# A change to a kernel

A Trainium2 kernel in raw Bass. Each change is traced through the code before it is run; then its result is given, and at the end why.

## The inputs

From the reference program:

~~~python
kernel_name = 'mk_adaln_ffn_d2_seqx_r8_3db213'
~~~

The reference program's inputs, by name, type and shape:

~~~text
x: float32 [128, 32, 256]
itok_B_0_7: int32 [128]
fside_8xS_0: float32 [8, 32]
itok_B_0_6: int32 [128]
L0_cond_weights: float32 [8, 32, 32]
L0_ffn_gate_w: float32 [8, 256]
L0_ffn_w1: float32 [8, 176, 256]
L0_ffn_w2: float32 [8, 256, 176]
L0_ffn_w3: float32 [8, 176, 256]
L0_ffn_sw1: float32 [352, 256]
L0_ffn_sw2: float32 [256, 352]
L0_ffn_sw3: float32 [352, 256]
L1_cond_W: float32 [256, 256]
L1_cond_A: float32 [8, 16, 256]
L1_cond_Bm: float32 [8, 256, 16]
L1_cond_scalings: float32 [8]
L1_ffn_w_gating: float32 [2, 256, 1024]
L1_ffn_w_linear: float32 [1024, 256]
~~~

## The kernel

This version passes the check below. Parts that the changes do not touch are left out, as marked.

~~~python
from contextlib import ExitStack
import numpy as np
import concourse.bass as bass
from concourse import mybir
F32 = mybir.dt.float32
F32R = mybir.dt.float32r
BF16 = mybir.dt.bfloat16
F8 = mybir.dt.float8e4
I32 = mybir.dt.int32
ALU = mybir.AluOpType
ACT = mybir.ActivationFunctionType
AX = mybir.AxisListType
P = 128
BATCH, CH, D = 128, 32, 256
TOK = BATCH * CH
TILES = TOK // P
GT = 4
GTOK = GT * P
GROUPS = TILES // GT
BPT = P // CH
E, INNER = 8, 176
SHARED = 2 * INNER
HALF = INNER // 2
SC = 118
SCH = [(0, SC), (SC, SC), (2 * SC, SHARED - 2 * SC)]
KC = D // P
HID = 1024
HC = HID // P
SLOT_TILES = 2 * TILES + E
PAIRS = SLOT_TILES // 2
QUADS = SLOT_TILES // 4
W_STEPS = QUADS - 2
TAIL = 2 * TILES
TROW = 34
C_ID, C_LOW, C_BLK, C_CH, C_N16, C_PART, C_DESC, C_EXCL, C_J = 0, 128, 256, 260, 261, 262, 264, 272, 336
C_PACK = C_J + SLOT_TILES
C_DUMP = C_PACK + SLOT_TILES
C_COLS = C_DUMP + E
FP8_MAX = 240.0
COND = ((0, 1), (2, 4))
def adaln_ffn(nc, ids, consts, table, x, gate, sw13, sw2, rw13, rw2, l1w, scal, wgate, wlin, out, slots_in, slots_out):
    x_t = x.rearrange("(g j p) f -> g p j f", j=GT, p=P)
    out_t = out.rearrange("(g j p) f -> g p j f", j=GT, p=P)
    sin_t = slots_in[0:SLOT_TILES * P].rearrange("(i j p) f -> i p j f", j=2, p=P)
# ... lines 45 to 47 left out
    with ctx:
        base = [(nc.sbuf_base + 63) // 64 * 64]
        def at(name, shape, dt, place=None):
            place = base if place is None else place
            size = int(np.prod(shape[1:])) * mybir.dt.size(dt)
            t = nc.alloc_sbuf_tensor_at(name, shape, dt, offset=place[0])
            place[0] += (size + 63) // 64 * 64
            return t
        def sem(name):
            return ctx.enter_context(nc.semaphore(name))
        def psum(name, shape, dt=F32):
            return ctx.enter_context(nc.psum_tensor(name, shape, dt))
        cst = at("cst", [P, C_COLS], F32)
# ... lines 61 to 66 left out
        amask = at("amask", [P, BATCH], F32)
# ... lines 68 to 76 left out
        xt = at("xt", [P, TILES, D], F32)
        ring_at = base[0]
# ... lines 79 to 102 left out
        wl8 = at("wl8", [P, HC, D], F8, pc)
        assert pc[0] <= top_at, (pc[0], top_at)
        pa = [ring_at]
        idi = at("idi", [P, 2, BATCH], I32, pa)
        idf = at("idf", [P, 2, BATCH], F32, pa)
        sel = at("sel", [P, TILES, BPT], F32, pa)
        subj = at("subj", [P, TILES], F32, pa)
        rowi = at("rowi", [P, TILES], I32, pa)
        wrow = at("wrow", [P, TILES, TROW], F32, pa)
        gatew = at("gatew", [P, KC, E], F32, pa)
        scl = at("scl", [P, 1], F32, pa)
        bd = at("bd", [P, GT, BPT, CH], F32, pa)
        xtr = at("xtr", [P, 2, GT, D], F32, pa)
        xtT = at("xtT", [P, GT, KC, P], F32, pa)
        routing_at = pa[0]
        swst = at("swst", [P, KC * 2 * SHARED], F32, pa)
        sw2st = at("sw2st", [SC, 3 * D], F32, pa)
        px = [pc[0]]
# ... lines 121 to 128 left out
        hidden_s = hidden("", ps_)
        assert ps_[0] <= routing_at, (ps_[0], routing_at)
        pl = [rings_at]
        hidden_late = hidden("_late", pl)
# ... lines 133 to 169 left out
        xm = at("xm", [P, 2, GT, D], F32, q)
# ... lines 171 to 179 left out
        act8 = at("act8", [P, HC, GTOK], F8, q)
        ob = at("ob", [P, GT, D], BF16, q)
        fin = at("fin", [P, 2, GT, D], F32, q)
        assert q[0] <= after_routed
        bank = [psum(f"bank{i}", [P, 512]) for i in range(8)]
        S = {}
        def s(name):
            if name not in S:
                S[name] = sem(name)
            return S[name]
        for name in ("ids_in const_in gate_in sw_in x_ready rows_ready zeroed c_link c_prep rowi_ready bd_ready "
                     "cond_done xt_ready T_done xtT_ready logit_psum logit_kept "
                     "m_sub m_exp r_ob r_rank r_link r_slots r_pads r_expert sw_hi sw_split scattered "
                     "xs_in xs_T xs_hi xs_split g_done u_done sil_ready h_ready hh_ready hs_split z_done z_added "
                     "rw_in rw_hi rw_split "
                     "xr_T xr_hi xr_split up_done silr_ready hr_ready hr_T hr_hi hr_split y_done y_kept "
                     "l1_in l1_hi l1_ready y_stored "
                     "comb_a comb_done xm_T xm_hi xm_split xa_done xa_m xa_hi xa_split H_done h8_ready "
                     "gate_done up2_done gel_ready ff1_ready act_ready act8_ready down_done ob_ready fin_ready").split():
            s(name)
        x_in = [sem(f"x_in{g}") for g in range(GROUPS)]
        w_in = [sem(f"w_in{g}") for g in range(GROUPS)]
        xt_kept = [sem(f"xt_kept{k}") for k in range(2)]
        xg_in = [sem(f"xg_in{k}") for k in range(2)]
        y_out = [sem(f"y_out{k}") for k in range(2)]
        yg_in = [sem(f"yg_in{k}") for k in range(2)]
        o_out = [sem(f"o_out{k}") for k in range(2)]
        ident = cst[:, C_ID:C_ID + P]
        block = ctx.enter_context(nc.Block())
        @block.sync
        def _(sp):
            sp.dma_start(cst[:, :], consts).then_inc(s("const_in"), 16)
            sp.dma_start(idi[:, :, :], ids.partition_broadcast(P)).then_inc(s("ids_in"), 16)
            for g in range(GROUPS):
                if g == 2:
                    sp.wait_ge(w_in[0], 16 * GT)
                sp.dma_start(xres[:, g * GT:(g + 1) * GT, :], x_t[g]).then_inc(x_in[g], 16)
                if g == 0:
                    sp.dma_start(gatew[:, :, :], gate).then_inc(s("gate_in"), 16)
                    sp.dma_start(scl[:, :], scal).then_inc(s("gate_in"), 16)
                if g == 2:
                    sp.dma_start(swst[:, :], sw13).then_inc(s("sw_in"), 16)
                    sp.dma_start(sw2st[:, :], sw2).then_inc(s("sw_in"), 16)
            for g in range(GROUPS):
                sp.wait_ge(x_in[g], 16)
                sp.sem_inc(s("x_ready"), 1)
            sp.wait_ge(s("c_prep"), 3)
            sp.dma_start(tail, zero[:, :].unsqueeze(1).broadcast_to([P, SLOT_TILES - TAIL, D])).then_inc(s("zeroed"), 16)
            with sp.Fori(0, GROUPS // 2) as half:
                for k in range(2):
                    i = half * 2 + k
                    sp.wait_ge(s("xt_ready"), i * GT + GT)
                    sp.dma_start(xt[:, bass.ds(i * GT, GT), :], xtr[:, k]).then_inc(xt_kept[k], 16)
            sp.wait_ge(xt_kept[0], 16 * GROUPS // 2)
            sp.dma_start(xs[:, :, :], xt[:, 0:GT, :]).then_inc(s("xs_in"), 16)
            sp.wait_ge(xt_kept[1], 16 * GROUPS // 2)
            sp.dma_start(w13raw[:, :, :].rearrange("p a f -> p (a f)"), rw13.rearrange("p a f -> p (a f)")).then_inc(s("rw_in"), 16)
            sp.dma_start(w2raw[:, :, :].rearrange("p a f -> p (a f)"), rw2.rearrange("p a f -> p (a f)")).then_inc(s("rw_in"), 16)
            with sp.Fori(1, GROUPS) as i:
                sp.wait_ge(s("xs_T"), i)
                sp.dma_start(xs[:, :, :], xt[:, bass.ds(i * GT, GT), :]).then_inc(s("xs_in"), 16)
            sp.wait_ge(s("scattered"), 16 * (2 * TILES + E))
            sp.wait_ge(s("xs_in"), 16 * GROUPS)
            sp.dma_start(xg[:, 0], sin_t[0]).then_inc(xg_in[0], 16)
            sp.dma_start(xg[:, 1], sin_t[1]).then_inc(xg_in[1], 16)
            sp.dma_start(l1st[:, :, :], l1w).then_inc(s("l1_in"), 16)
            for k in range(2):
                sp.wait_ge(s("xr_T"), k + 1)
                sp.dma_start(xg[:, k], sin_t[k + 2]).then_inc(xg_in[k], 16)
            with sp.Fori(1, PAIRS // 2 - 1) as half:
                i = half * 2
                for k in range(2):
                    sp.wait_ge(s("xr_T"), i + k + 1)
                    sp.dma_start(xg[:, k], sin_t[bass.ds(i + k + 2, 1)].rearrange("a p j f -> p (a j) f")).then_inc(xg_in[k], 16)
                    sp.wait_ge(s("y_kept"), i + k - 1)
                    sp.dma_start(sout_t[bass.ds(i + k - 2, 1)].rearrange("a p j f -> p (a j) f"), yr[:, k].rearrange("p (j f) -> p j f", j=2)).then_inc(y_out[k], 16)
                for st, src, cols in ((wgst, wgate, KC * 2 * HID // W_STEPS), (wlst, wlin, HC * D // W_STEPS)):
                    sp.dma_start(st[:, bass.ds(half * cols - cols, cols)], src[:, bass.ds(half * cols - cols, cols)]
# ... lines 258 to 261 left out
            for k in range(2):
                sp.wait_ge(y_out[k], 16 * PAIRS // 2)
            sp.sem_inc(s("y_stored"), 1)
            with sp.Fori(0, GROUPS // 2) as half:
                i = half * 2
                for k in range(2):
                    sp.wait_ge(s("fin_ready"), (i + k) * 2 + 2)
                    sp.dma_start(out_t[bass.ds(i + k, 1)].rearrange("a p j f -> p (a j) f"), fin[:, k]).then_inc(o_out[k], 16)
            for k in range(2):
                sp.wait_ge(o_out[k], 16 * GROUPS // 2)
        @block.gpsimd
        def _(pool):
            pool.memset(onesc[:, :], 1.0).then_inc(s("c_prep"), 1)
            pool.memset(onesb[:, :], 1.0).then_inc(s("c_prep"), 1)
            pool.memset(zero[:, :], 0.0).then_inc(s("c_prep"), 1)
            pool.wait_ge(s("rowi_ready"), 1)
            for g in range(GROUPS):
                for t in range(g * GT, (g + 1) * GT):
                    pool.indirect_dma_start(out=wrow[:, t, :], out_offset=None, in_=table,
                                            in_offset=bass.IndirectOffsetOnAxis(rowi[:, t:t + 1], 0)).then_inc(w_in[g], 16)
                if g >= 1:
                    pool.wait_ge(w_in[g - 1], 16 * GT)
                    pool.sem_inc(s("rows_ready"), 1)
            pool.wait_ge(w_in[GROUPS - 1], 16 * GT)
            pool.sem_inc(s("rows_ready"), 1)
            pool.wait_ge(s("r_slots"), 1)
            pool.wait_ge(s("zeroed"), 16)
            for k in range(2):
                pool.wait_ge(xt_kept[k], 16 * GROUPS // 2)
            for t in range(TILES):
                for k in range(2):
                    pool.indirect_dma_start(out=slots_in, out_offset=bass.IndirectOffsetOnAxis(slot[:, k, t:t + 1], 0),
                                            in_=xt[:, t, :], in_offset=None).then_inc(s("scattered"), 16)
            pool.wait_ge(s("r_pads"), 1)
            for e in range(E):
                pool.indirect_dma_start(out=slots_in, out_offset=bass.IndirectOffsetOnAxis(padi[:, e:e + 1], 0),
                                        in_=zero[:, :], in_offset=None).then_inc(s("scattered"), 16)
            pool.wait_ge(s("y_stored"), 1)
            def gather(g):
                if g >= 2:
                    pool.wait_ge(s("comb_done"), (g - 1) * GT)
                for j in range(GT):
                    for k, buf in enumerate((ga, gb)):
                        pool.indirect_dma_start(out=buf[:, g % 2, j, :], out_offset=None, in_=slots_out,
                                                in_offset=bass.IndirectOffsetOnAxis(slot[:, k, g * GT + j:g * GT + j + 1], 0)
                                                ).then_inc(yg_in[g % 2], 16)
            def final(g):
                for h in range(2):
                    pool.wait_ge(s("ob_ready"), g * 2 + h + 1)
                    if h == 0 and g >= 2:
                        pool.wait_ge(o_out[g % 2], 16 * (g // 2))
                    pool.tensor_tensor(fin[:, g % 2, 2 * h:2 * h + 2, :].rearrange("p a b -> p (a b)"),
                                       xm[:, g % 2, 2 * h:2 * h + 2, :].rearrange("p a b -> p (a b)"),
                                       ob[:, 2 * h:2 * h + 2, :].rearrange("p a b -> p (a b)"), ALU.add
                                       ).then_inc(s("fin_ready"), 1)
            gather(0)
            gather(1)
            for g in range(GROUPS):
                if g >= 1:
                    final(g - 1)
                if g + 2 < GROUPS:
                    gather(g + 2)
            final(GROUPS - 1)
        @block.scalar
        def _(act):
            def conditioned(i, k):
                if not isinstance(i, int) or i >= 2:
                    act.wait_ge(xt_kept[k], i * 8 - 8 * k)
                    act.wait_ge(s("T_done"), i * 2 - 2)
                for j in range(GT):
                    act.wait_ge(s("cond_done"), i * GT + j // 2 * 2 + 2)
                    act.activation(xtr[:, k, j, :], bank[COND[k][j // 2]][:, (j % 2) * D:(j % 2 + 1) * D], ACT.Identity,
                                   bias=wrow[:, bass.ds(i * GT + j, 1), CH:CH + 1].rearrange("p a b -> p (a b)")
                                   ).then_inc(s("xt_ready"), 1)
            conditioned(0, 0)
            conditioned(1, 1)
# ... lines 338 to 343 left out
            def shared_x_hi(i, first=False):
                act.wait_ge(s("xs_T"), i + 1)
                if not first:
                    act.wait_ge(s("u_done"), i * 3)
                for c in range(KC):
                    act.activation(xsh[:, c, :], bank[4 + c][:, :], ACT.Copy).then_inc(s("xs_hi"), 1)
            def shared_act(i, buffers=hidden_s, first=False):
                sil, hsf, hsh, _ = buffers
                for c, (_, rows) in enumerate(SCH):
                    b = c % 2
                    act.wait_ge(s("g_done"), i * 3 + c + 1)
                    if c >= 2:
                        act.wait_ge(s("h_ready"), i * 3 + c - 1)
                    act.activation(sil[0:rows, b, :], bank[b][0:rows, :], ACT.Silu).then_inc(s("sil_ready"), 1)
                    act.wait_ge(s("h_ready"), i * 3 + c + 1)
                    if c == 0 and not first:
                        act.wait_ge(s("z_done"), i * 2)
                    act.activation(hsh[0:rows, c, :], hsf[0:rows, b, :], ACT.Copy).then_inc(s("hh_ready"), 1)
            def routed_weight_hi(i):
                act.wait_ge(s("rw_in"), 32)
# ... lines 364 to 368 left out
            shared_x_hi(0, True)
            act.wait_ge(s("m_sub"), 1)
            act.activation(r2[:, :, :], r1[:, :, :], ACT.Exp).then_inc(s("m_exp"), 1)
            shared_act(0, first=True)
            shared_x_hi(1)
            routed_weight_hi(0)
            with act.Fori(1, GROUPS - 1) as i:
# ... lines 376 to 441 left out
            def ffn(g, first=False, last=False):
                for c in range(HC):
                    gelu(g, c, first)
                if not last:
                    x_hi(g + 1)
                down_out(g, 0, first)
                if not last:
                    xa_hi(g + 1)
                down_out(g, 1, first)
# ... lines 451 to 457 left out
        def _(dve):
            def stand(g, col):
                if not isinstance(g, int):
                    dve.tensor_copy(spare[:, col:col + 1], cst[:, 0:1])
            links = [0]
            def link(ins):
                links[0] += 1
                ins.then_inc(s("c_link"), 1)
                dve.wait_ge(s("c_link"), links[0])
            dve.wait_ge(s("ids_in"), 16)
            dve.wait_ge(s("const_in"), 16)
            link(dve.tensor_copy(idf[:, :, :], idi[:, :, :]))
            link(dve.tensor_tensor(sel[:, :, :], idf[:, 0, :].rearrange("p (t b) -> p t b", b=BPT),
                                   cst[:, C_BLK:C_BLK + BPT].unsqueeze(1).broadcast_to([P, TILES, BPT]), ALU.mult))
            link(dve.tensor_reduce(subj[:, :], sel[:, :, :], AX.X, ALU.add))
            dve.tensor_scalar(rowi[:, :], subj[:, :], float(CH), cst[:, C_CH:C_CH + 1], ALU.mult, ALU.add
                              ).then_inc(s("rowi_ready"), 1)
            dve.tensor_copy(lowb[:, :], cst[:, C_LOW:C_LOW + P])
            def block_diagonal(i):
                if isinstance(i, int) and i == 0:
                    dve.wait_ge(w_in[0], 16 * GT)
                else:
                    dve.wait_ge(s("rows_ready"), i + 1)
                    dve.wait_ge(s("cond_done"), i * GT)
                dve.tensor_tensor(
                    bd[:, :, :, :], wrow[:, bass.ds(i * GT, GT), 0:CH].unsqueeze(2).broadcast_to([P, GT, BPT, CH]),
                    cst[:, C_BLK:C_BLK + BPT].unsqueeze(1).unsqueeze(3).broadcast_to([P, GT, BPT, CH]), ALU.mult
                    ).then_inc(s("bd_ready"), 1)
            def keep_xT(i, first=False):
                if not first:
                    dve.wait_ge(s("logit_psum"), i)
                for h in range(2):
                    dve.wait_ge(s("T_done"), i * 2 + h + 1)
                    dve.tensor_copy(xtT[:, 2 * h:2 * h + 2].rearrange("p a b c -> p (a b c)"),
                                    bank[6 + h][:, :]).then_inc(s("xtT_ready"), 1)
            def keep_logits(i):
                dve.wait_ge(s("logit_psum"), i + 1)
                dve.tensor_copy(logit[:, bass.ds(i * GT, GT), :].rearrange("p a b -> p (a b)"),
                                bank[3][:, 0:GT * E]).then_inc(s("logit_kept"), 1)
            def keep_xT_logits(i):
                keep_xT(i)
                keep_logits(i - 1)
            block_diagonal(0)
            block_diagonal(1)
            dve.wait_ge(s("gate_in"), 32)
            dve.tensor_scalar(amask[:, :], idf[:, 1, :], cst[:, C_N16:C_N16 + 1], scl[:, 0:1], ALU.is_equal, ALU.mult)
            block_diagonal(2)
            keep_xT(0, True)
            dve.wait_ge(s("sw_in"), 32)
            dve.wait_ge(s("sw_hi"), 1)
            dve.tensor_tensor(sw13l[:, :, :].rearrange("p a b -> p (a b)"), swst[:, :],
# ... lines 509 to 512 left out
                block_diagonal(i + 2)
                keep_xT_logits(i)
            for i in range(GROUPS - 2, GROUPS):
                keep_xT_logits(i)
            keep_logits(GROUPS - 1)
            def shared_x_lo(i):
                for c in range(KC):
                    dve.wait_ge(s("xs_hi"), i * KC + c + 1)
                    dve.tensor_tensor(xsl[:, c, :], bank[4 + c][:, :], xsh[:, c, :].bitcast(F32),
                                      ALU.subtract).then_inc(s("xs_split"), 1)
            def shared_mul(i, chunks=range(3), buffers=hidden_s):
                sil, hsf, hsh, hsl = buffers
                for c in chunks:
                    rows, b = SCH[c][1], c % 2
                    dve.wait_ge(s("sil_ready"), i * 3 + c + 1)
                    dve.wait_ge(s("u_done"), i * 3 + c + 1)
                    dve.tensor_tensor(hsf[0:rows, b, :], sil[0:rows, b, :], bank[2 + b][0:rows, :],
                                      ALU.mult).then_inc(s("h_ready"), 1)
                    dve.wait_ge(s("hh_ready"), i * 3 + c + 1)
                    dve.tensor_tensor(hsl[0:rows, c, :], hsf[0:rows, b, :], hsh[0:rows, c, :].bitcast(F32),
                                      ALU.subtract).then_inc(s("hs_split"), 1)
            def add_shared(i):
                for h in range(2):
                    dve.wait_ge(s("z_done"), i * 2 + h + 1)
                    rows = xres[:, bass.ds(i * GT + 2 * h, 2), :].rearrange("p a b -> p (a b)")
                    dve.tensor_tensor(rows, rows, bank[6 + h][:, :], ALU.add).then_inc(s("z_added"), 1)
            def routed_weight_lo(i):
                dve.wait_ge(s("rw_hi"), i + 1)
# ... lines 541 to 545 left out
            def over_e(v):
                return v.unsqueeze(2).broadcast_to([P, TILES, E])
            desc = cst[:, C_DESC:C_DESC + E].unsqueeze(1).broadcast_to([P, TILES, E])
            dve.wait_ge(s("logit_kept"), GROUPS)
            link(dve.tensor_reduce(s1[:, :], logit[:, :, :], AX.X, ALU.max))
            dve.tensor_tensor(r1[:, :, :], logit[:, :, :], over_e(s1[:, :]), ALU.subtract).then_inc(s("m_sub"), 1)
            shared_x_lo(0)
            dve.wait_ge(s("m_exp"), 1)
            link(dve.tensor_reduce(s2[:, :], r2[:, :, :], AX.X, ALU.add))
            link(dve.reciprocal(s1[:, :], s2[:, :]))
# ... lines 556 to 648 left out
            def combine_a(g, k, j):
                dve.scalar_tensor_tensor(ga[:, k, j, :], ga[:, k, j, :], prob[:, 0, bass.ds(g * GT + j, 1)],
                                         xres[:, bass.ds(g * GT + j, 1), :].rearrange("p a b -> p (a b)"),
                                         ALU.mult, ALU.add).then_inc(s("comb_a"), 1)
            def combine_b(g, k, j):
                dve.wait_ge(s("comb_a"), g * GT + j + 1)
                dve.scalar_tensor_tensor(xm[:, k, j, :], gb[:, k, j, :], prob[:, 1, bass.ds(g * GT + j, 1)],
                                         ga[:, k, j, :], ALU.mult, ALU.add).then_inc(s("comb_done"), 1)
            def gathered(g, k):
                dve.wait_ge(yg_in[k], g * 64 + 128 - 64 * k)
            def x_lo(g):
                for c in range(KC):
                    dve.wait_ge(s("xm_hi"), g * KC + c + 1)
                    dve.tensor_tensor(xml[:, c, :], bank[4 + c][:, :], xmh[:, c, :].bitcast(F32),
                                      ALU.subtract).then_inc(s("xm_split"), 1)
            def xa_mask(g):
                nb = GT * BPT
                dve.wait_ge(s("xa_done"), g + 1)
                dve.tensor_tensor(xaf[:, :].rearrange("p (b c) -> p b c", b=nb), bank[4][:, :].rearrange("p (b c) -> p b c", b=nb),
                                  amask[:, bass.ds(g * nb, nb)].unsqueeze(2).broadcast_to([P, nb, CH]),
                                  ALU.mult).then_inc(s("xa_m"), 1)
            def xa_lo(g):
                dve.wait_ge(s("xa_hi"), g + 1)
# ... lines 672 to 678 left out
            def gated(g, c, first):
# ... lines 680 to 685 left out
                if c >= 1:
                    dve.wait_ge(s("act_ready"), g * HC + c)
                dve.tensor_tensor(actb[:, c % 4, :], gel[:, b, :], ff1[:, b, :], ALU.mult).then_inc(s("act_ready"), 1)
                if c >= 1:
                    to_act8(c - 1)
                if c == HC - 1:
                    dve.wait_ge(s("act_ready"), g * HC + HC)
                    stand(g, 0)
                    to_act8(c)
            def to_act8(c):
                dve.tensor_scalar(act8[:, c, :], actb[:, c % 4, :], FP8_MAX, -FP8_MAX, ALU.min, ALU.max,
                                  saturate=False).then_inc(s("act8_ready"), 1)
            dve.wait_ge(s("y_stored"), 1)
            shared_mul(GROUPS - 1, buffers=hidden_late)
            gathered(0, 0)
            for j in range(GT):
                combine_a(0, 0, j)
            for j in range(GT):
                combine_b(0, 0, j)
            add_shared(GROUPS - 1)
            x_lo(0)
            xa_mask(0)
            xa_lo(0)
            to_h8(0, 0)
            def ffn(g, k, first, last):
                if not last:
                    gathered(g + 1, 1 - k)
                    for j in range(GT):
                        combine_a(g + 1, 1 - k, j)
                for c in range(HC):
                    gated(g, c, first)
                    if last:
                        continue
                    if 1 <= c <= GT:
                        if not first and c % 2 == 1:
                            dve.wait_ge(s("fin_ready"), g * 2 - 1 + c // 2)
                        combine_b(g + 1, 1 - k, c - 1)
                if not last:
                    x_lo(g + 1)
                    xa_mask(g + 1)
                    xa_lo(g + 1)
                    to_h8(g + 1, 1 - k)
            ffn(0, 0, True, False)
            with dve.Fori(0, GROUPS // 2 - 1) as half:
                for k in range(2):
                    ffn(half * 2 + 1 + k, 1 - k, False, False)
            ffn(GROUPS - 1, 1, False, True)
        @block.tensor
        def _(pe):
            def stand(g, bk):
                if not isinstance(g, int):
                    pe.matmul(bank[bk][0:32, 0:2], onesc[:, 0:32], onesc[:, 0:2], start=True, stop=True)
            def three(dst, ah, al, bh, bl, first, last):
                pe.matmul(dst, al, bh, start=first, stop=False, skip_group_check=True)
                pe.matmul(dst, ah, bl, start=False, stop=False, skip_group_check=True)
                return pe.matmul(dst, ah, bh, start=False, stop=last, skip_group_check=True)
            def shared_T(i, first=False):
                pe.wait_ge(s("xs_in"), (i + 1) * 16)
                if not first:
                    pe.wait_ge(s("xs_split"), i * KC)
                for c in range(KC):
                    for j in range(GT):
                        ins = pe.transpose(bank[4 + c][:, j * P:(j + 1) * P], xs[:, j, c * P:(c + 1) * P], ident)
                ins.then_inc(s("xs_T"), 1)
            def condition(i, k):
                pe.wait_ge(s("bd_ready"), i + 1)
                pe.wait_ge(s("x_ready"), i + 1)
                if not isinstance(i, int) or i >= 2:
                    pe.wait_ge(s("xt_ready"), i * GT - GT)
                for j in range(GT):
                    pe.matmul(bank[COND[k][j // 2]][:, (j % 2) * D:(j % 2 + 1) * D], bd[:, j].rearrange("p a b -> p (a b)"),
                              xres[:, bass.ds(i * GT + j, 1), :].rearrange("p a b -> p (a b)"),
                              start=True, stop=True).then_inc(s("cond_done"), 1)
            def transpose_xt(i, k, first=False):
                for h in range(2):
                    pe.wait_ge(s("xt_ready"), i * GT + 2 * h + 2)
                    if not first:
                        pe.wait_ge(s("xtT_ready"), i * 2)
                    for j in range(2 * h, 2 * h + 2):
                        for c in range(KC):
                            col = ((j - 2 * h) * KC + c) * P
                            ins = pe.transpose(bank[6 + h][:, col:col + P], xtr[:, k, j, c * P:(c + 1) * P], ident)
                    ins.then_inc(s("T_done"), 1)
            def router(i, first=False):
                pe.wait_ge(s("gate_in"), 32)
                pe.wait_ge(s("xtT_ready"), i * 2 + 2)
                if not first:
                    pe.wait_ge(s("logit_kept"), i)
                for j in range(GT):
                    for c in range(KC):
                        ins = pe.matmul(bank[3][:, j * E:(j + 1) * E], xtT[:, j, c, :], gatew[:, c, :],
                                        start=(c == 0), stop=(c == KC - 1), skip_group_check=True)
                ins.then_inc(s("logit_psum"), 1)
            condition(0, 0)
# ... lines 780 to 789 left out
                    router(i - 1)
            condition(GROUPS - 1, 1)
            transpose_xt(GROUPS - 2, 0)
            router(GROUPS - 3)
            transpose_xt(GROUPS - 1, 1)
            router(GROUPS - 2)
            shared_T(0, True)
            router(GROUPS - 1)
            def ranks():
                pe.wait_ge(s("r_ob"), 1)
                pe.wait_ge(s("h_ready"), 2)
                hot = ohb[:, :, :].rearrange("p t e -> p (t e)")
                pe.matmul(bank[3][:, 0:TILES * E], lowb[:, :], hot, start=True, stop=False, skip_group_check=True)
                pe.wait_ge(s("c_prep"), 3)
                for d in range(1, TILES):
                    pe.matmul(bank[3][:, d * E:TILES * E], onesb[:, :], hot[:, 0:(TILES - d) * E],
                              start=False, stop=(d == TILES - 1), skip_group_check=True)
                pe.matmul(bank[3][:, TILES * E:TILES * E + E], onesb[:, :], cntb[:, :], start=False, stop=True,
                          skip_group_check=True).then_inc(s("r_rank"), 1)
            def shared_up(i, first=False):
                pe.wait_ge(s("xs_split"), (i + 1) * KC)
                for c, (r0, rows) in enumerate(SCH):
                    for bk, off, done in ((c % 2, 0, "g_done"), (2 + c % 2, SHARED, "u_done")):
                        if c >= 2 or not first:
                            pe.wait_ge(s("sil_ready" if bk < 2 else "h_ready"), i * 3 + (c - 1 if c >= 2 else 0))
                        for k in range(KC):
                            col = off + r0
                            ins = three(bank[bk][0:rows, :], sw13h[:, k, col:col + rows], sw13l[:, k, col:col + rows],
                                        xsh[:, k, :], xsl[:, k, :], k == 0, k == KC - 1)
                        ins.then_inc(s(done), 1)
            def shared_down(i, buffers=hidden_s, first=False):
                _, _, hsh, hsl = buffers
                if not first:
                    pe.wait_ge(s("z_added"), i * 2)
                for c, (_, rows) in enumerate(SCH):
                    pe.wait_ge(s("hs_split"), i * 3 + c + 1)
                    for j in range(GT):
                        ins = three(bank[6 + j // 2][:, (j % 2) * D:(j % 2 + 1) * D],
                                    hsh[0:rows, c, j * P:(j + 1) * P], hsl[0:rows, c, j * P:(j + 1) * P],
                                    sw2h[0:rows, c, :], sw2l[0:rows, c, :], c == 0 and j % 2 == 0, c == 2)
                        if c == 2 and j % 2 == 1:
                            ins.then_inc(s("z_done"), 1)
# ... lines 832 to 908 left out
            def mid_T(g, k, first=False):
                pe.wait_ge(s("comb_done"), (g + 1) * GT)
                if not first:
                    pe.wait_ge(s("h8_ready"), g * KC)
                for c in range(KC):
                    for j in range(GT):
                        ins = pe.transpose(bank[4 + c][:, j * P:(j + 1) * P], xm[:, k, j, c * P:(c + 1) * P], ident)
                ins.then_inc(s("xm_T"), 1)
            def adapters_down(g):
                pe.wait_ge(s("xm_split"), (g + 1) * KC)
                for c in range(KC):
                    ins = three(bank[4][:, :], l1h[:, 2, c * P:(c + 1) * P], l1l[:, 2, c * P:(c + 1) * P],
                                xmh[:, c, :], xml[:, c, :], c == 0, c == KC - 1)
                ins.then_inc(s("xa_done"), 1)
            def linear(g):
                for o in range(KC):
                    if o == 1:
                        pe.wait_ge(s("xa_m"), g + 1)
                    o_at = slice(o * P, (o + 1) * P)
                    for c in range(KC):
                        three(bank[5 - o][:, :], l1h[:, c, o_at], l1l[:, c, o_at], xmh[:, c, :], xml[:, c, :], c == 0, False)
                pe.wait_ge(s("xa_split"), g + 1)
                for o in range(KC):
                    o_at = slice(o * P, (o + 1) * P)
                    three(bank[5 - o][:, :], l1h[:, 3, o_at], l1l[:, 3, o_at], xah[:, :], xal[:, :], False, True
                          ).then_inc(s("H_done"), 1)
            def ffn_up(g, k, c, first):
# ... lines 936 to 938 left out
                if c >= 2 or not first:
                    pe.wait_ge(s("ff1_ready"), g * HC + c - 1)
                stand(g, b)
                for half, bk, done in ((0, b, "gate_done"), (1, 2 + b, "up2_done")):
# ... lines 943 to 946 left out
            def ffn_down(g, half, first):
                if not first:
                    pe.wait_ge(s("ob_ready"), g * 2)
                elif half == 0:
                    pe.wait_ge(s("z_added"), 2 * GROUPS)
                pe.wait_ge(s("act8_ready"), (g + 1) * HC)
                stand(g, 6 + half)
                for j in range(2 * half, 2 * half + 2):
                    for c in range(HC):
                        ins = pe.matmul(bank[6 + j // 2][:, (j % 2) * D:(j % 2 + 1) * D], act8[:, c, j * P:(j + 1) * P],
                                        wl8[:, c, :], start=(c == 0), stop=(c == HC - 1), skip_group_check=True)
                    if j % 2 == 1:
                        ins.then_inc(s("down_done"), 1)
            shared_up(GROUPS - 1)
            pe.wait_ge(s("y_kept"), PAIRS)
            shared_down(GROUPS - 1, hidden_late)
            pe.wait_ge(s("l1_ready"), 2)
            mid_T(0, 0, True)
            adapters_down(0)
            linear(0)
            def ffn(g, k, first=False, last=False):
                for c in range(HC):
                    ffn_up(g, k, c, first)
                if not last:
                    mid_T(g + 1, 1 - k)
                ffn_down(g, 0, first)
                if not last:
                    adapters_down(g + 1)
                    linear(g + 1)
                ffn_down(g, 1, first)
# ... lines 977 to 1000 left out
def kernel(x, itok_B_0_7, fside_8xS_0, itok_B_0_6, L0_cond_weights, L0_ffn_gate_w, L0_ffn_w1, L0_ffn_w2, L0_ffn_w3,
# ... lines 1002 to 1006 left out
    sw2 = np.zeros((3, SC, D), f)
    for c, (r0, rows) in enumerate(SCH):
        sw2[c, :rows] = L0_ffn_sw2.T[r0:r0 + rows]
    table = np.concatenate([L0_cond_weights.reshape(E * CH, CH), fside_8xS_0.reshape(E * CH, 1), np.zeros((E * CH, 1), f)], 1)
    l1w = np.stack([L1_cond_W.T[:P], L1_cond_W.T[P:],
                    np.concatenate([L1_cond_A.reshape(P, D).T[:P], L1_cond_A.reshape(P, D).T[P:]], 1),
                    L1_cond_Bm.transpose(0, 2, 1).reshape(P, D)], 1)
    ins = {
        "ids": np.stack([itok_B_0_7, itok_B_0_6]),
        "consts": _constants(),
        "table": table,
        "x": x.reshape(TOK, D),
# ... lines 1019 to 1030 left out
    for name, a in ins.items():
        a = np.ascontiguousarray(a)
        arrays[f"in_{name}"] = a
        args.append(nc.dram_tensor(f"in_{name}", a.shape, mybir.dt.from_np(a.dtype), kind="ExternalInput").ap())
    out = nc.dram_tensor("out_x", (TOK, D), F32, kind="ExternalOutput").ap()
    slots_in = nc.dram_tensor("slots_in", ((SLOT_TILES + E) * P, D), F32).ap()
    slots_out = nc.dram_tensor("slots_out", (SLOT_TILES * P, D), F32).ap()
# ... lines 1038 to 1041 left out
~~~

## The check

Each version is built for the chip and then run in the instruction-level simulator with its race detector on. The run must end, and the outputs must be finite and agree with the reference within bounds. A version can fail by a data race, a semaphore race, a deadlock, NaN or inf, wrong values, a read of memory that it has not written, or a refusal by the build. The simulator fills memory that was never written with NaN and refuses most reads of bytes that still belong to an earlier tile.

## Change 1, to the kernel above

~~~diff
--- before.py
+++ after.py
@@ -37,8 +37,8 @@
 C_DUMP = C_PACK + SLOT_TILES
 C_COLS = C_DUMP + E
 FP8_MAX = 240.0
-COND = ((0, 1), (2, 4))
-def adaln_ffn(nc, ids, consts, table, x, gate, sw13, sw2, rw13, rw2, l1w, scal, wgate, wlin, out, slots_in, slots_out):
+COND = ((0, 1), (2, 3))
+def adaln_ffn(nc, subjects, adapters, consts, table, x, gate, sw13, sw2, rw13, rw2, l1w, scal, wgate, wlin, out, slots_in, slots_out):
     x_t = x.rearrange("(g j p) f -> g p j f", j=GT, p=P)
     out_t = out.rearrange("(g j p) f -> g p j f", j=GT, p=P)
     sin_t = slots_in[0:SLOT_TILES * P].rearrange("(i j p) f -> i p j f", j=2, p=P)
@@ -103,10 +103,8 @@
         wl8 = at("wl8", [P, HC, D], F8, pc)
         assert pc[0] <= top_at, (pc[0], top_at)
         pa = [ring_at]
-        idi = at("idi", [P, 2, BATCH], I32, pa)
-        idf = at("idf", [P, 2, BATCH], F32, pa)
-        sel = at("sel", [P, TILES, BPT], F32, pa)
-        subj = at("subj", [P, TILES], F32, pa)
+        idi = at("idi", [P, BATCH], I32, pa)
+        subj = at("subj", [P, TILES], I32, pa)
         rowi = at("rowi", [P, TILES], I32, pa)
         wrow = at("wrow", [P, TILES, TROW], F32, pa)
         gatew = at("gatew", [P, KC, E], F32, pa)
@@ -114,6 +112,7 @@
         bd = at("bd", [P, GT, BPT, CH], F32, pa)
         xtr = at("xtr", [P, 2, GT, D], F32, pa)
         xtT = at("xtT", [P, GT, KC, P], F32, pa)
+        pa[0] = max(pa[0], ring_at + 4 * 10 * GTOK)
         routing_at = pa[0]
         swst = at("swst", [P, KC * 2 * SHARED], F32, pa)
         sw2st = at("sw2st", [SC, 3 * D], F32, pa)
@@ -187,7 +186,7 @@
             if name not in S:
                 S[name] = sem(name)
             return S[name]
-        for name in ("ids_in const_in gate_in sw_in x_ready rows_ready zeroed c_link c_prep rowi_ready bd_ready "
+        for name in ("ids_in subj_in const_in gate_in sw_in x_ready rows_ready zeroed c_link c_prep rowi_ready bd_ready "
                      "cond_done xt_ready T_done xtT_ready logit_psum logit_kept "
                      "m_sub m_exp r_ob r_rank r_link r_slots r_pads r_expert sw_hi sw_split scattered "
                      "xs_in xs_T xs_hi xs_split g_done u_done sil_ready h_ready hh_ready hs_split z_done z_added "
@@ -195,28 +194,31 @@
                      "xr_T xr_hi xr_split up_done silr_ready hr_ready hr_T hr_hi hr_split y_done y_kept "
                      "l1_in l1_hi l1_ready y_stored "
                      "comb_a comb_done xm_T xm_hi xm_split xa_done xa_m xa_hi xa_split H_done h8_ready "
-                     "gate_done up2_done gel_ready ff1_ready act_ready act8_ready down_done ob_ready fin_ready").split():
+                     "gate_done up2_done gel_ready ff1_ready act_ready act8_ready down_done ob_ready fin_ready last0 last1").split():
             s(name)
         x_in = [sem(f"x_in{g}") for g in range(GROUPS)]
         w_in = [sem(f"w_in{g}") for g in range(GROUPS)]
         xt_kept = [sem(f"xt_kept{k}") for k in range(2)]
         xg_in = [sem(f"xg_in{k}") for k in range(2)]
         y_out = [sem(f"y_out{k}") for k in range(2)]
+        first_in = [sem(f"first_in{j}") for j in range(GT)]
         yg_in = [sem(f"yg_in{k}") for k in range(2)]
         o_out = [sem(f"o_out{k}") for k in range(2)]
         ident = cst[:, C_ID:C_ID + P]
         block = ctx.enter_context(nc.Block())
         @block.sync
         def _(sp):
+            sp.dma_start(subj[:, :], subjects).then_inc(s("subj_in"), 16)
             sp.dma_start(cst[:, :], consts).then_inc(s("const_in"), 16)
-            sp.dma_start(idi[:, :, :], ids.partition_broadcast(P)).then_inc(s("ids_in"), 16)
             for g in range(GROUPS):
-                if g == 2:
+                if g == 1:
                     sp.wait_ge(w_in[0], 16 * GT)
                 sp.dma_start(xres[:, g * GT:(g + 1) * GT, :], x_t[g]).then_inc(x_in[g], 16)
                 if g == 0:
                     sp.dma_start(gatew[:, :, :], gate).then_inc(s("gate_in"), 16)
                     sp.dma_start(scl[:, :], scal).then_inc(s("gate_in"), 16)
+                if g == 1:
+                    sp.dma_start(idi[:, :], adapters.partition_broadcast(P)).then_inc(s("ids_in"), 16)
                 if g == 2:
                     sp.dma_start(swst[:, :], sw13).then_inc(s("sw_in"), 16)
                     sp.dma_start(sw2st[:, :], sw2).then_inc(s("sw_in"), 16)
@@ -225,14 +227,18 @@
                 sp.sem_inc(s("x_ready"), 1)
             sp.wait_ge(s("c_prep"), 3)
             sp.dma_start(tail, zero[:, :].unsqueeze(1).broadcast_to([P, SLOT_TILES - TAIL, D])).then_inc(s("zeroed"), 16)
-            with sp.Fori(0, GROUPS // 2) as half:
+            def keep_xt(i, k):
+                sp.wait_ge(s("xt_ready"), i * GT + GT)
+                sp.dma_start(xt[:, bass.ds(i * GT, GT), :], xtr[:, k]).then_inc(xt_kept[k], 16)
+            with sp.Fori(0, GROUPS // 2 - 1) as half:
                 for k in range(2):
-                    i = half * 2 + k
-                    sp.wait_ge(s("xt_ready"), i * GT + GT)
-                    sp.dma_start(xt[:, bass.ds(i * GT, GT), :], xtr[:, k]).then_inc(xt_kept[k], 16)
-            sp.wait_ge(xt_kept[0], 16 * GROUPS // 2)
+                    keep_xt(half * 2 + k, k)
+            sp.wait_ge(xt_kept[0], 16 * (GROUPS // 2 - 1))
             sp.dma_start(xs[:, :, :], xt[:, 0:GT, :]).then_inc(s("xs_in"), 16)
-            sp.wait_ge(xt_kept[1], 16 * GROUPS // 2)
+            for k in range(2):
+                keep_xt(GROUPS - 2 + k, k)
+            for k in range(2):
+                sp.wait_ge(xt_kept[k], 16 * GROUPS // 2)
             sp.dma_start(w13raw[:, :, :].rearrange("p a f -> p (a f)"), rw13.rearrange("p a f -> p (a f)")).then_inc(s("rw_in"), 16)
             sp.dma_start(w2raw[:, :, :].rearrange("p a f -> p (a f)"), rw2.rearrange("p a f -> p (a f)")).then_inc(s("rw_in"), 16)
             with sp.Fori(1, GROUPS) as i:
@@ -262,13 +268,18 @@
             for k in range(2):
                 sp.wait_ge(y_out[k], 16 * PAIRS // 2)
             sp.sem_inc(s("y_stored"), 1)
-            with sp.Fori(0, GROUPS // 2) as half:
+            with sp.Fori(0, GROUPS // 2 - 1) as half:
                 i = half * 2
                 for k in range(2):
                     sp.wait_ge(s("fin_ready"), (i + k) * 2 + 2)
                     sp.dma_start(out_t[bass.ds(i + k, 1)].rearrange("a p j f -> p (a j) f"), fin[:, k]).then_inc(o_out[k], 16)
-            for k in range(2):
-                sp.wait_ge(o_out[k], 16 * GROUPS // 2)
+            sp.wait_ge(s("fin_ready"), 2 * GROUPS - 2)
+            sp.dma_start(out_t[GROUPS - 2], fin[:, 0]).then_inc(o_out[0], 16)
+            for h, ready in ((0, "last0"), (1, "last1")):
+                sp.wait_ge(s(ready), 1)
+                sp.dma_start(out_t[GROUPS - 1][:, 2 * h:2 * h + 2, :], fin[:, 1, 2 * h:2 * h + 2, :]).then_inc(o_out[1], 16)
+            sp.wait_ge(o_out[0], 16 * GROUPS // 2)
+            sp.wait_ge(o_out[1], 16 * GROUPS // 2 + 16)
         @block.gpsimd
         def _(pool):
             pool.memset(onesc[:, :], 1.0).then_inc(s("c_prep"), 1)
@@ -304,7 +315,7 @@
                     for k, buf in enumerate((ga, gb)):
                         pool.indirect_dma_start(out=buf[:, g % 2, j, :], out_offset=None, in_=slots_out,
                                                 in_offset=bass.IndirectOffsetOnAxis(slot[:, k, g * GT + j:g * GT + j + 1], 0)
-                                                ).then_inc(yg_in[g % 2], 16)
+                                                ).then_inc(yg_in[g % 2] if g else first_in[j], 16)
             def final(g):
                 for h in range(2):
                     pool.wait_ge(s("ob_ready"), g * 2 + h + 1)
@@ -321,7 +332,6 @@
                     final(g - 1)
                 if g + 2 < GROUPS:
                     gather(g + 2)
-            final(GROUPS - 1)
         @block.scalar
         def _(act):
             def conditioned(i, k):
@@ -369,6 +379,8 @@
             shared_x_hi(0, True)
             act.wait_ge(s("m_sub"), 1)
             act.activation(r2[:, :, :], r1[:, :, :], ACT.Exp).then_inc(s("m_exp"), 1)
+            for k in range(2):
+                act.wait_ge(xt_kept[k], 16 * GROUPS // 2)
             shared_act(0, first=True)
             shared_x_hi(1)
             routed_weight_hi(0)
@@ -464,12 +476,8 @@
                 links[0] += 1
                 ins.then_inc(s("c_link"), 1)
                 dve.wait_ge(s("c_link"), links[0])
-            dve.wait_ge(s("ids_in"), 16)
+            dve.wait_ge(s("subj_in"), 16)
             dve.wait_ge(s("const_in"), 16)
-            link(dve.tensor_copy(idf[:, :, :], idi[:, :, :]))
-            link(dve.tensor_tensor(sel[:, :, :], idf[:, 0, :].rearrange("p (t b) -> p t b", b=BPT),
-                                   cst[:, C_BLK:C_BLK + BPT].unsqueeze(1).broadcast_to([P, TILES, BPT]), ALU.mult))
-            link(dve.tensor_reduce(subj[:, :], sel[:, :, :], AX.X, ALU.add))
             dve.tensor_scalar(rowi[:, :], subj[:, :], float(CH), cst[:, C_CH:C_CH + 1], ALU.mult, ALU.add
                               ).then_inc(s("rowi_ready"), 1)
             dve.tensor_copy(lowb[:, :], cst[:, C_LOW:C_LOW + P])
@@ -490,17 +498,18 @@
                     dve.wait_ge(s("T_done"), i * 2 + h + 1)
                     dve.tensor_copy(xtT[:, 2 * h:2 * h + 2].rearrange("p a b c -> p (a b c)"),
                                     bank[6 + h][:, :]).then_inc(s("xtT_ready"), 1)
-            def keep_logits(i):
+            def keep_logits(i, bk=5):
                 dve.wait_ge(s("logit_psum"), i + 1)
                 dve.tensor_copy(logit[:, bass.ds(i * GT, GT), :].rearrange("p a b -> p (a b)"),
-                                bank[3][:, 0:GT * E]).then_inc(s("logit_kept"), 1)
-            def keep_xT_logits(i):
+                                bank[bk][:, 0:GT * E]).then_inc(s("logit_kept"), 1)
+            def keep_xT_logits(i, bk=5):
                 keep_xT(i)
-                keep_logits(i - 1)
+                keep_logits(i - 1, bk)
             block_diagonal(0)
             block_diagonal(1)
             dve.wait_ge(s("gate_in"), 32)
-            dve.tensor_scalar(amask[:, :], idf[:, 1, :], cst[:, C_N16:C_N16 + 1], scl[:, 0:1], ALU.is_equal, ALU.mult)
+            dve.wait_ge(s("ids_in"), 16)
+            dve.tensor_scalar(amask[:, :], idi[:, :], cst[:, C_N16:C_N16 + 1], scl[:, 0:1], ALU.is_equal, ALU.mult)
             block_diagonal(2)
             keep_xT(0, True)
             dve.wait_ge(s("sw_in"), 32)
@@ -513,8 +522,7 @@
                 block_diagonal(i + 2)
                 keep_xT_logits(i)
             for i in range(GROUPS - 2, GROUPS):
-                keep_xT_logits(i)
-            keep_logits(GROUPS - 1)
+                keep_xT_logits(i, 1)
             def shared_x_lo(i):
                 for c in range(KC):
                     dve.wait_ge(s("xs_hi"), i * KC + c + 1)
@@ -546,10 +554,11 @@
             def over_e(v):
                 return v.unsqueeze(2).broadcast_to([P, TILES, E])
             desc = cst[:, C_DESC:C_DESC + E].unsqueeze(1).broadcast_to([P, TILES, E])
+            shared_x_lo(0)
+            keep_logits(GROUPS - 1, 1)
             dve.wait_ge(s("logit_kept"), GROUPS)
             link(dve.tensor_reduce(s1[:, :], logit[:, :, :], AX.X, ALU.max))
             dve.tensor_tensor(r1[:, :, :], logit[:, :, :], over_e(s1[:, :]), ALU.subtract).then_inc(s("m_sub"), 1)
-            shared_x_lo(0)
             dve.wait_ge(s("m_exp"), 1)
             link(dve.tensor_reduce(s2[:, :], r2[:, :, :], AX.X, ALU.add))
             link(dve.reciprocal(s1[:, :], s2[:, :]))
@@ -655,7 +664,7 @@
                 dve.scalar_tensor_tensor(xm[:, k, j, :], gb[:, k, j, :], prob[:, 1, bass.ds(g * GT + j, 1)],
                                          ga[:, k, j, :], ALU.mult, ALU.add).then_inc(s("comb_done"), 1)
             def gathered(g, k):
-                dve.wait_ge(yg_in[k], g * 64 + 128 - 64 * k)
+                dve.wait_ge(yg_in[k], g * 64 + 64 * k)
             def x_lo(g):
                 for c in range(KC):
                     dve.wait_ge(s("xm_hi"), g * KC + c + 1)
@@ -697,11 +706,12 @@
                                   saturate=False).then_inc(s("act8_ready"), 1)
             dve.wait_ge(s("y_stored"), 1)
             shared_mul(GROUPS - 1, buffers=hidden_late)
-            gathered(0, 0)
             for j in range(GT):
+                dve.wait_ge(first_in[j], 32)
                 combine_a(0, 0, j)
-            for j in range(GT):
-                combine_b(0, 0, j)
+                if j >= 1:
+                    combine_b(0, 0, j - 1)
+            combine_b(0, 0, GT - 1)
             add_shared(GROUPS - 1)
             x_lo(0)
             xa_mask(0)
@@ -730,6 +740,14 @@
                 for k in range(2):
                     ffn(half * 2 + 1 + k, 1 - k, False, False)
             ffn(GROUPS - 1, 1, False, True)
+            for h in range(2):
+                dve.wait_ge(s("ob_ready"), 2 * GROUPS - 1 + h)
+                if h == 0:
+                    dve.wait_ge(o_out[1], 16 * (GROUPS // 2 - 1))
+                dve.tensor_tensor(fin[:, 1, 2 * h:2 * h + 2, :].rearrange("p a b -> p (a b)"),
+                                  xm[:, 1, 2 * h:2 * h + 2, :].rearrange("p a b -> p (a b)"),
+                                  ob[:, 2 * h:2 * h + 2, :].rearrange("p a b -> p (a b)"), ALU.add
+                                  ).then_inc(s(f"last{h}"), 1)
         @block.tensor
         def _(pe):
             def stand(g, bk):
@@ -766,14 +784,14 @@
                             col = ((j - 2 * h) * KC + c) * P
                             ins = pe.transpose(bank[6 + h][:, col:col + P], xtr[:, k, j, c * P:(c + 1) * P], ident)
                     ins.then_inc(s("T_done"), 1)
-            def router(i, first=False):
+            def router(i, first=False, bk=5):
                 pe.wait_ge(s("gate_in"), 32)
                 pe.wait_ge(s("xtT_ready"), i * 2 + 2)
                 if not first:
                     pe.wait_ge(s("logit_kept"), i)
                 for j in range(GT):
                     for c in range(KC):
-                        ins = pe.matmul(bank[3][:, j * E:(j + 1) * E], xtT[:, j, c, :], gatew[:, c, :],
+                        ins = pe.matmul(bank[bk][:, j * E:(j + 1) * E], xtT[:, j, c, :], gatew[:, c, :],
                                         start=(c == 0), stop=(c == KC - 1), skip_group_check=True)
                 ins.then_inc(s("logit_psum"), 1)
             condition(0, 0)
@@ -790,11 +808,12 @@
                     router(i - 1)
             condition(GROUPS - 1, 1)
             transpose_xt(GROUPS - 2, 0)
-            router(GROUPS - 3)
+            pe.wait_ge(s("logit_kept"), GROUPS - 3)
+            shared_T(0, True)
+            router(GROUPS - 3, bk=1)
             transpose_xt(GROUPS - 1, 1)
-            router(GROUPS - 2)
-            shared_T(0, True)
-            router(GROUPS - 1)
+            router(GROUPS - 2, bk=1)
+            router(GROUPS - 1, bk=1)
             def ranks():
                 pe.wait_ge(s("r_ob"), 1)
                 pe.wait_ge(s("h_ready"), 2)
@@ -809,6 +828,8 @@
             def shared_up(i, first=False):
                 pe.wait_ge(s("xs_split"), (i + 1) * KC)
                 for c, (r0, rows) in enumerate(SCH):
+                    if c == 1 and first:
+                        pe.wait_ge(s("logit_kept"), GROUPS)
                     for bk, off, done in ((c % 2, 0, "g_done"), (2 + c % 2, SHARED, "u_done")):
                         if c >= 2 or not first:
                             pe.wait_ge(s("sil_ready" if bk < 2 else "h_ready"), i * 3 + (c - 1 if c >= 2 else 0))
@@ -817,11 +838,12 @@
                             ins = three(bank[bk][0:rows, :], sw13h[:, k, col:col + rows], sw13l[:, k, col:col + rows],
                                         xsh[:, k, :], xsl[:, k, :], k == 0, k == KC - 1)
                         ins.then_inc(s(done), 1)
-            def shared_down(i, buffers=hidden_s, first=False):
+            def shared_down(i, buffers=hidden_s, first=False, chunks=range(3)):
                 _, _, hsh, hsl = buffers
                 if not first:
                     pe.wait_ge(s("z_added"), i * 2)
-                for c, (_, rows) in enumerate(SCH):
+                for c in chunks:
+                    rows = SCH[c][1]
                     pe.wait_ge(s("hs_split"), i * 3 + c + 1)
                     for j in range(GT):
                         ins = three(bank[6 + j // 2][:, (j % 2) * D:(j % 2 + 1) * D],
@@ -949,19 +971,23 @@
                     pe.wait_ge(s("ob_ready"), g * 2)
                 elif half == 0:
                     pe.wait_ge(s("z_added"), 2 * GROUPS)
-                pe.wait_ge(s("act8_ready"), (g + 1) * HC)
+                pe.wait_ge(s("act8_ready"), g * HC + HC - 1)
                 stand(g, 6 + half)
-                for j in range(2 * half, 2 * half + 2):
-                    for c in range(HC):
-                        ins = pe.matmul(bank[6 + j // 2][:, (j % 2) * D:(j % 2 + 1) * D], act8[:, c, j * P:(j + 1) * P],
-                                        wl8[:, c, :], start=(c == 0), stop=(c == HC - 1), skip_group_check=True)
-                    if j % 2 == 1:
-                        ins.then_inc(s("down_done"), 1)
+                for c in range(HC):
+                    if c == HC - 1 and half == 0:
+                        pe.wait_ge(s("act8_ready"), (g + 1) * HC)
+                        stand(g, 7)
+                    for j in range(2 * half, 2 * half + 2):
+                        ins = pe.matmul(bank[6 + half][:, (j % 2) * D:(j % 2 + 1) * D], act8[:, c, j * P:(j + 1) * P],
+                                        wl8[:, c, :], start=(c == 0 and j % 2 == 0), stop=(c == HC - 1),
+                                        skip_group_check=True)
+                ins.then_inc(s("down_done"), 1)
             shared_up(GROUPS - 1)
             pe.wait_ge(s("y_kept"), PAIRS)
-            shared_down(GROUPS - 1, hidden_late)
+            shared_down(GROUPS - 1, hidden_late, chunks=range(2))
             pe.wait_ge(s("l1_ready"), 2)
             mid_T(0, 0, True)
+            shared_down(GROUPS - 1, hidden_late, chunks=[2])
             adapters_down(0)
             linear(0)
             def ffn(g, k, first=False, last=False):
@@ -1012,7 +1038,8 @@
                     np.concatenate([L1_cond_A.reshape(P, D).T[:P], L1_cond_A.reshape(P, D).T[P:]], 1),
                     L1_cond_Bm.transpose(0, 2, 1).reshape(P, D)], 1)
     ins = {
-        "ids": np.stack([itok_B_0_7, itok_B_0_6]),
+        "subjects": np.repeat(itok_B_0_7, CH).reshape(TILES, P).T,
+        "adapters": itok_B_0_6,
         "consts": _constants(),
         "table": table,
         "x": x.reshape(TOK, D),
~~~

### Trace

1. Hunks in order.
   - COND's second pair goes from banks 2,4 to 2,3; the kernel takes `subjects` and `adapters` instead of `ids`.
   - `idi` shrinks, `idf` and `sel` go, `subj` becomes I32, and `pa` is padded to `ring_at + 4 * 10 * GTOK`.
   - New semaphores: `subj_in`, `last0`, `last1`, `first_in`.
   - SP: input order changes, the first `xs` load sits between `xt` stores 5 and 6, and the output tail is unrolled.
   - Pool: group 0 gathers on `first_in[j]`; `final(7)` is dropped.
   - Act: waits on `xt_kept` before `shared_act(0)`.
   - DVE: `rowi` comes from `subj`; logits come from bank 5, then bank 1; `shared_x_lo(0)` is earlier; `gathered` is recounted; combines interleave; the last add is new.
   - PE: router banks, an earlier `shared_T(0)`, a `logit_kept` wait, a split `shared_down`, and `ffn_down` with c outermost.
   - Host: `subjects` and `adapters` arrays.

2. Inputs. GROUPS = 8, TILES = 32, BATCH = 128. `np.repeat(.., 32).reshape(32,128).T` is [128,32], so `subj[p,t]` is the subject of token t*128+p, the value the removed selection and reduce formed. The dict order matches the signature. `subj` is written under `subj_in`, and DVE waits 16 before `rowi`. Int32 inputs are converted to fp32 on VectorE and exact below 2^24, as the Trainium skill says of its compute; both pointer scalars of `amask` are fp32. `idi` is waited through `ids_in`. Its DMA follows SP's wait on `w_in[0]`, which needs only `subj_in`, `const_in`, `rowi_ready` and Pool. No cycle. The removed `link` calls take their increments and waits with them, since the count is kept in Python.

3. Space and overlay. New `pa`: 512+128+128+4352+64+64+2048 = 7296, `xtr` to 15488, `xtT` to 19584, padded to 20480 bytes. If the hidden set is ten 512-column fp32 rows, it takes 20480, so `ps_[0] <= routing_at` holds with equality. The body of `hidden` and `ps_`'s start are left out.
   Can a hidden write reach `xtr` while a store still reads it? The new act waits `xt_kept[k] >= 64` precede `sil`; `hsf` and `hsl` by DVE follow `sil_ready`, and `hsh` is act itself. PE's reads of `xtr` precede `g_done`, since its matmuls complete in order. PE's reads of `xtT` and `gatew` end with `logit_psum` 8, which DVE meets in `keep_logits(7, 1)` before any `shared_mul`. Closed.

4. SP's `xt` stores. The loop runs half = 0..2, groups 0..5. `xt_kept[0]` is then 48 with three stores issued, so the wait for 48 covers group 0, the only one `xs` reads. Groups 6 and 7 follow. `conditioned(6)` needs 48 on `xt_kept[0]`, and `conditioned(7)` needs 56-8 = 48 on `xt_kept[1]`; both are met without the `xs` DMA's consumer. The waits for 64 precede the `w13raw` load and later `xs` loads. Closed.

5. PSUM during routing. The DVE loop, whose header is left out, must end with `block_diagonal(7)`, so i = 5, and it keeps logits 0..4 from bank 5. PE reaches `condition(7,1)`, `transpose_xt(6)`, then `logit_kept >= 5`.
   Does `shared_T(0)` overwrite bank 5 too early? Five kept means router 4's copy is finished. Bank 4 is no longer in COND. Bank 1 for router 5: `transpose_xt(6)` waited `xt_ready >= 28`, so act has read group 6 out of banks 0,1. Group 7 is in banks 2,3. Closed.

6. Deadlock in that tail. `keep_xT(6)` needs `logit_psum` 6: router 5 is issued before `transpose_xt(7)`, which needs `xtT_ready` 14 from `keep_xT(6)`. Router 6 needs `logit_kept` 6, from `keep_logits(5, 1)`. `keep_xT(7)` needs 7, from router 6. Router 7 needs `xtT_ready` 16 and `logit_kept` 7. DVE's `shared_x_lo(0)` needs `xs_hi`, made by act after `conditioned(7)` and `xs_T` 1, already issued on PE. Act waits `m_sub` only after that. No cycle.

7. `shared_up(0)`. Chunk 0 takes banks 0 and 2, free since `xt_ready` 32 in `transpose_xt(7)`. Chunk 1 takes 1 and 3, with `logit_kept >= 8` before it, so the copy of bank 1 is over. That copy comes after `shared_x_lo(0)` and needs nothing from chunk 1. Closed.

8. Gathers. `first_in[j]` gets two DMAs, 32, waited before `combine_a(0,0,j)`. The rest: g=1 needs 128, g=2 128, g=3 256, g=6 384, g=7 512. `yg_in[0]` holds groups 2,4,6 and `yg_in[1]` groups 1,3,5,7 at 128 each: all exact. `combine_b(0,0,j-1)` finds `gb` landed and waits `comb_a`.

9. Split `shared_down(7)`. Chunks 0,1 accumulate in banks 6,7; `mid_T(0)` writes 4,5; chunk 2 continues without a start. `mid_T` waits `comb_done` 4, which DVE issues before `add_shared(7)`, so the later `z_done` is not needed first. `hs_split` for all chunks precedes the combines. The producer of `l1_ready` is left out; no printed DVE line after `y_stored` makes it. No cycle shown.

10. `ffn_down`. With c outermost, two output halves share a bank. `start=(c == 0 and j % 2 == 0)` clears the bank's bits; the odd j at c = 0 overwrites clear bits, and later c add. This is the first-matmul-only idiom the Trainium skill gives for groups sharing a bank. The full `act8_ready` wait is in half 0 only, but half 1 follows it on PE.
    Does `stand(g, 7)` inside half 0 clobber bank 7 while act reads it? `ob_ready >= g*2` was waited, so both halves of group g-1 are out, and half 1 restarts the bank. `down_done` still rises once per half.

11. Last output. Pool ends with `final(6)`, so `fin_ready` is 14, which SP waits. DVE waits `ob_ready` 15 and 16 (two per group) and `o_out[1] >= 48`, the stores of groups 1,3,5. `fin[:,1]` is thus free. `xm` group 7 was written by DVE and its completion came back through `comb_done`, PE and `xm_hi`. SP stores each half after `last0` and `last1`; finals are 64 and 48+32 = 80 = 64+16. `combine_b` in `ffn(6)` needs `fin_ready` up to 12, met by Pool. The waits in `down_out` are left out; group 7 needs only group 6's adds for `ob` reuse, and those remain.

12. No fault found. The riskiest access is `shared_T(0)` into bank 5 while the router used it, closed by `pe.wait_ge(s("logit_kept"), GROUPS - 3)`; next is hidden data over `xtr`, closed by act's `xt_kept` waits. What remains is the unseen placement of `xs` and `xsl`, now written earlier. The forecast is a pass.

Verdict before the run: it passes the check (chance of passing: 83 in 100).

### Result

The version passed the check.

## Why change 1 passed

A near version failed with a data race:

~~~text
RaceCondition: Single-core race (core 0)
WRITE(hsh_100) without proper synchronization with prior op READ(xtr_91) that updates xt_kept0 to 64, but this WRITE only waited on xt_kept0 >= 48. The prior op is SDMA packets on HWDGE queue of SP (qSPDynamicHW) engines 0,1,2,3,4,5,6,7,8,9,10,11,12,13,14,15 (#23 on engine 0).
Prior Instruction I-224 :  SP DMACopy wait:S[xt_ready]>=28 out=[dt.float32@xt_64_set+6144:[[8192, 128], [1, 1024]]] in=[dt.float32@xtr_91_set:[[2048, 128], [1, 1024]]] queue=qSPDynamicHW mode=Copy oob_is_err=True cce_op=AluOpType.bypass single_packet=False ant_dge_precooked=False  update:S[xt_kept0]+=16
[cut]
~~~

From that version to this one:

~~~diff
--- before.py
+++ after.py
@@ -380,4 +380,6 @@
             act.wait_ge(s("m_sub"), 1)
             act.activation(r2[:, :, :], r1[:, :, :], ACT.Exp).then_inc(s("m_exp"), 1)
+            for k in range(2):
+                act.wait_ge(xt_kept[k], 16 * GROUPS // 2)
             shared_act(0, first=True)
             shared_x_hi(1)
~~~

In the kernel before the change, SP waited for `xt_kept[0]` at 64 before the first `xs` load, and that load was queued after the last `xt` stores. Act reaches `shared_act(0)` only through `xs_T`, so the hidden buffers came after the group 6 store. The Trainium skill adds that a later descriptor's completion on a DMA engine's queue means earlier ones have finished reading, which likely covered the group 7 store.

The change issues that load after a wait for only 48, ahead of the stores of groups 6 and 7. The old chain no longer says they have read `xtr`.

The near version's message shows the gap. I-224 waits `xt_ready` at 28 and writes `xt` at +6144, which is 6*4*256, so it is group 6. It brings `xt_kept0` to 64, while the `hsh` write had waited only for 48. `hsh` is written by act inside `shared_act`, and the reported conflict shows that it shares bytes with `xtr`.

`act.wait_ge(xt_kept[k], 16 * GROUPS // 2)` for both k, before `shared_act(0, first=True)`, requires all eight stores to have landed. DVE's `hsf` and `hsl` writes follow through `sil_ready` and `hh_ready`. Deciding rule, from code and message: before compute overwrites the source of an SP store, it needs a wait, its own or one it is ordered after, that shows the store's read done: the store's own full count, or a later count on the same queue that covers it.

The trace in hindsight. The forecast was right. Step 3 decided it: it asked whether a hidden write can reach `xtr` while a store still reads it, and closed that with the act waits for 64. Step 4 supplied why 48 covers only three of the four even groups. The sum 7296, the end 15488, the gather counts and the final 64 and 80 all recount. Step 3's 20480 bytes of hidden rows rested on the left-out `hidden` and `ps_`; the build accepted the space, and the message shows that `hsh` and `xtr` conflict. Step 12's doubt about the earlier `xs` and `xsl` writes is settled for the simulator only; nothing was run on a chip.

To carry over. When a DMA load is moved ahead of earlier-queued stores, check which later writes relied on its wait or queue place to know that those stores had read their source. Compute that reuses that memory needs a wait, its own or one it is ordered after, that shows the last store's read done, such as a wait for that store's full count.
